# A change to a kernel

A Trainium2 kernel in raw Bass. Each change is traced through the code before it is run; then its result is given, and at the end why.

## The inputs

The reference program's inputs, by name, type and shape:

~~~text
x: float32 [4, 512, 256]
ctx_1024: float32 [4, 512, 256]
g_xattn: float32 [2]
g_ffn: float32 [2]
L0_ffn_gate_w: float32 [32, 256]
L0_ffn_expert_gate: float32 [32, 128, 256]
L0_ffn_expert_up: float32 [32, 128, 256]
L0_ffn_expert_down: float32 [32, 256, 128]
L0_ffn_shared_gate_w: float32 [128, 256]
L0_ffn_shared_up_w: float32 [128, 256]
L0_ffn_shared_down_w: float32 [256, 128]
L1_xattn_w_sim: float32 [768]
L1_xattn_b_sim: float32 [1]
L1_xattn_W_qv: float32 [1024, 256]
L1_xattn_b_qv: float32 [256]
L1_ffn_gate_w: float32 [8, 256]
L1_ffn_gate_bias: float32 [8]
L1_ffn_w1: float32 [8, 256, 256]
L1_ffn_w3: float32 [8, 256, 256]
L1_ffn_w2: float32 [8, 256, 256]
L1_ffn_sw1: float32 [512, 256]
L1_ffn_sw3: float32 [512, 256]
L1_ffn_sw2: float32 [256, 512]
~~~

## The kernel

This version passes the check below. Parts that the changes do not touch are left out, as marked.

~~~python
from contextlib import ExitStack
import concourse.bass as bass
from concourse import mybir
P = 128
BATCH, SEQ, DIM = 4, 512, 256
TOKENS = BATCH * SEQ
TILES = TOKENS // P
TPB = SEQ // P
CH = DIM // P
HEADS, HD = 16, 16
PAIRS = HEADS // 2
BAND = 64
WIN = P + 2 * BAND
# ... lines 14 to 23 left out
WCOLS = 2 * CH * FF + DIM
E0, TOP0, GROUPS0, TOPG0 = 32, 8, 8, 4
E1, TOP1 = 8, 2
SH0, SH1 = 1, 4
# ... lines 28 to 34 stand in the diff
ALU = mybir.AluOpType
ACT = mybir.ActivationFunctionType
AX_X = mybir.AxisListType.X
F32 = mybir.dt.float32
# ... lines 39 to 43 left out
RMAX = bass.bass_isa.ReduceOp.max
RADD = bass.bass_isa.ReduceOp.add
# ... lines 46 to 49 left out
def gated_xattn_moe_kernel(nc, x_in, kt_in, v_in, ctx_in, ctxt_in, consts_in, gates_in, rw0_in, w0_in,
                           wsim_in, w1row_in, bsim_in, wqv_in, bqv_in, rw1_in, rbias1_in, w1_in, out):
    ctx = ExitStack()
    with ctx:
        def sb(name, shape, dt, scope=ctx):
            return scope.enter_context(nc.sbuf_tensor(name, shape, dt))
        def sem(name):
            return ctx.enter_context(nc.semaphore(name))
        bank = [ctx.enter_context(nc.psum_tensor(f"bank{i}", [P, 512], F32)) for i in range(8)]
        x = sb("x", [P, TILES, DIM], F32)
# ... lines 60 to 62 left out
        band_f32 = consts[:, P + 2:P + 2 + TPB * WIN]
# ... lines 64 to 70 left out
        rows = [nc.dram_tensor(f"token_rows{L}", (TOKENS, ROW[L]), F32).ap() for L in range(2)]
        ybuf = [nc.dram_tensor(f"slot_rows{L}", (BLOCKS[L] * SLOTS, DIM), F32).ap() for L in range(2)]
# ... lines 73 to 78 left out
        vraw = sb("vraw", [P, 2, 5, DIM], F32, a0)
        band = sb("band", [P, TILES, WIN], BF16, a0)
        identb = sb("identb", [P, P], BF16, a0)
        qf = sb("qf", [P, 2, DIM], F32, a0)
# ... lines 83 to 93 left out
        xn = sb("xn", [P, TILES, DIM], F32)
        rraw = sb("rraw", [P, CH, E0], F32)
        rwhl = sb("rwhl", [P, CH, 2 * E0], F32R)
        rbias = sb("rbias", [P, E1], F32)
        iota_lo = band_f32[:, 2 * DIM:4 * DIM].bitcast(F16).rearrange("p (a j) -> p a j", j=8)
        iota_col = sb("iota_col", [P, BLOCKS[0], 8], F16)
        token_id = sb("token_id", [P, TILES], F32)
        thresholds = sb("thresholds", [P, 16], F32)
        part_id = sb("part_id", [P, 1], F32)
# ... lines 103 to 109 stand in the diff
        xl = sb("xl", [P, CH, TOKENS], F32R, dense)
        dense.close()
        xgt = sb("xgt", [P, 3, CH * P], F32, rt)
        ssil = sb("ssil", [P, 2, P], F32, rt)
        shid = sb("shid", [P, 2, P], F32, rt)
        sht = sb("sht", [P, 2, P], F32, rt)
        ysb = sb("ysb", [P, Y_RING, 2, DIM], F32, rt)
        yg1 = sb("yg1", [P, Y_TILES, TOP1, DIM], F32, rt)
        sb("tail_of_xl", [P, 8192 - 3 * CH * P - 6 * P - 2 * Y_RING * DIM - Y_TILES * TOP1 * DIM], F32, rt)
# ... lines 119 to 122 left out
        hid = sb("hid", [P, 2, 512], F32, rt)
        hidh = sb("hidh", [P, 2, 512], F32R, rt)
        hidl = sb("hidl", [P, 2, 512], F32R, rt)
        cw = sb("cw", [P, TILES, E0], F32, rt)
# ... lines 127 to 132 stand in the diff
        posn = sb("posn", [P, TILES, 8], F32, rt)
        slot_lo = sb("slot_lo", [P, TILES, 8], U32, rt)
        slot_hi = sb("slot_hi", [P, TILES, 8], U32, rt)
        posl = sb("posl", [P, TILES, 8], F16, rt)
# ... lines 137 to 141 left out
        diag = sb("diag", [E0, E0], F32, rt)
        incl = sb("incl", [E0, 1], F32, rt)
        started = sb("started", [E0, BLOCKS[0]], BF16, rt)
        row_e = sb("row_e", [1, BLOCKS[0]], F32, rt)
        expert = sb("expert", [1, BLOCKS[0]], I32, rt)
        wslot = sb("wslot", [1, BLOCKS[0]], I32, rt)
        needed = sb("needed", [1, BLOCKS[0]], I32, rt)
        freed = sb("freed", [1, E0], I32, rt)
        xg = sb("xg", [P, XG_RING, ROW[0]], F32, rt)
        sw = sb("sw", [P, W_RING, WCOLS], F32, rt)
        lgt = sb("lgt", [E0, 2, SEQ], F32, rt)
        lg = sb("lg", [P, TILES, E0], F32, rt)
        sc = sb("sc", [P, TILES, E0], F32, rt)
        msc = sb("msc", [P, TILES, E0], F32, rt)
        rep = sb("rep", [P, TILES, E0], F32, rt)
        selw = sb("selw", [P, TILES, E0], F32, rt)
# ... lines 158 to 166 left out
        yg0 = sb("yg0", [P, Y_TILES, TOP0, DIM], F32, a1)
        craw = sb("craw", [P, 2, CH, SEQ], F32, a1)
        traw = sb("traw", [P, 2, TPB, DIM], F32, a1)
# ... lines 170 to 175 left out
        wqv = sb("wqv", [P, 4 * CH, DIM], F32, a1)
# ... lines 177 to 201 left out
        s_x = [sem(f"x_loaded{b}") for b in range(BATCH)]
# ... lines 203 to 218 left out
        s_tq = s_xt = sem("q_or_slots_transposed")
# ... lines 220 to 232 left out
        LEFT = {
# ... lines 234 to 245 left out
            "cw": 1,
# ... lines 247 to 259 left out
            "hots": 16,
            "hotf": 15,
            "tab": 1,
            "idx": 1,
# ... lines 264 to 270 stand in the diff
            def __init__(self, n):
                self.n = {k: n * v for k, v in LEFT.items()}
                self.rs = sem(f"route_step{n}")
                self.wload = [sem(f"w_loaded_{i}_{n}") for i in range(2)]
# ... lines 275 to 286 left out
                self.cw = own["cw"]
# ... lines 288 to 306 left out
                self.exp = own["exp"]
                self.rows = own["rows"]
        moe = [Moe(0), Moe(1)]
# ... lines 310 to 312 left out
            "one")}
        s_out = sem("out_stored")
        s_tabs = sem("tables_filled")
        s_xtl = sem("slots_copied")
# ... lines 317 to 326 stand in the diff
        Q_TURN = (2, 4)
        def s_bank(k, par):
            return bank[TURN_BANKS[(10 * par + S_TURN[k]) % 4]]
        def q_bank(h, par):
            return bank[TURN_BANKS[(10 * par + Q_TURN[h]) % 4]]
        def bank_free(pe, t, turn):
            tt, before = (t, turn - 4) if turn >= 4 else (t - 1, turn + 6)
            if isinstance(tt, int) and (tt < 0 or (tt + 1 >= TILES and before in Q_TURN)):
                return
            if before in Q_TURN:
                pe.wait_ge(s_qst, 2 * (tt + 1) + Q_TURN.index(before) + 1)
            else:
                pe.wait_ge(s_p, 8 * tt + S_TURN.index(before) + 1)
# ... lines 340 to 345 left out
        def attention_tensor(pe):
# ... lines 347 to 349 left out
            def step(t, k, par, last):
                u = 8 * t + k
                if not last:
# ... lines 353 to 361 left out
                    if isinstance(t, int):
                        msk = band[:, t:t + 1, :].broadcast_to([P, 2, WIN])
                    else:
                        msk = band[:, bass.ds(t, 1), :].broadcast_to([P, 2, WIN])
# ... lines 366 to 383 left out
                if late(u, 5):
                    kk = (k - 5) % PAIRS
                    tt = t if k >= 5 else t - 1
                    pe.wait_ge(s_ptl, u - 4)
                    if kk == 0 or kk == 4:
                        if late(tt, 1):
                            pe.wait_ge(s_o, 2 * (2 * (tt - 1) + kk // 4 + 1))
# ... lines 391 to 413 left out
            pe.wait_ge(s_band, BATCH)
# ... lines 415 to 423 left out
        def q_stack(act, t, h, src):
# ... lines 425 to 427 left out
            nc.scalar.activation(qst[:, 4 * h:4 * h + 4, :], src[:, :].rearrange("p (a b) -> p a b", a=4),
                                 ACT.Copy).then_inc(s_qst, 1)
# ... lines 430 to 432 left out
        def k_hi(s):
# ... lines 434 to 437 left out
            nc.scalar.activation(parts[:, 0], raw, ACT.Copy).then_inc(s_khi, 1)
# ... lines 439 to 444 left out
        def v_act(g, j):
# ... lines 446 to 449 left out
            nc.scalar.activation(v_part(g, j), v_raw(g), ACT.Copy).then_inc(s_va, 1)
# ... lines 451 to 458 left out
        def attention_scalar(act):
# ... lines 460 to 466 left out
            def step(t, k, par, last):
                u = 8 * t + k
                if late(u, 3) and not (isinstance(u, int) and u - 3 >= UNITS):
# ... lines 470 to 472 left out
                    nc.scalar.activation(pth[:, (k + 1) % 4], bank[2 + (k + 1) % 2][:, :].rearrange("p (a b) -> p a b", a=2),
                                         ACT.Copy).then_inc(s_pth, 1)
# ... lines 475 to 503 left out
        def attention_vector(dve):
            def q_norm(t, par):
# ... lines 506 to 511 left out
                nc.vector.tensor_scalar(qf[:, par:par + 1], xt, mean, rs, ALU.subtract, ALU.mult).then_inc(s_qn, 1)
                xt = xt.rearrange("p t (a b) -> p (t a) b", a=PAIRS).unsqueeze(2).broadcast_to([P, PAIRS, 2, 32])
                nc.vector.tensor_scalar(qn[:, par, :, 0:2], xt, mean, rs, ALU.subtract, ALU.mult).then_inc(s_qn, 1)
# ... lines 515 to 518 left out
            def o_sum(t, h):
# ... lines 520 to 525 left out
                nc.vector.tensor_reduce(osum[:, h], ov[:, :, 0:3 * HD].rearrange("p a (c d) -> p a d c", c=3),
                                        AX_X, ALU.add).then_inc(s_o, 1)
# ... lines 528 to 532 left out
            nc.vector.tensor_copy(band[:, 0:TPB, :], band_f32.rearrange("p (t w) -> p t w", t=TPB)).then_inc(s_band, 1)
# ... lines 534 to 536 left out
            def step(t, k, par, last):
                u = 8 * t + k
                if not last:
                    dve.wait_ge(s_s, u + 1)
                    nc.vector.tensor_reduce(nmax[:, k % 4, :], s_bank(k, par)[:, :].rearrange("p (a b) -> p a b", a=2),
                                            AX_X, ALU.max, negate=True).then_inc(s_nm, 1)
# ... lines 543 to 561 left out
            dve.wait_ge(s_lnp[0], 2 * BATCH)
# ... lines 563 to 574 left out
        def attention_pool(pool):
# ... lines 576 to 581 left out
            def q_mask(t, par, h):
# ... lines 583 to 586 left out
                for hh in range(2):
                    m = head_mask[:, hh:hh + 1].unsqueeze(2).broadcast_to([P, 4, P])
                    nc.gpsimd.tensor_tensor(qm[:, par, hh, pairs], f32(qst[:, pairs, :]), m, ALU.mult).then_inc(s_qm, 1)
            def x_update(t, h):
                n = 2 * t + h
                pool.wait_ge(s_o, 2 * n + 2)
                nc.gpsimd.tensor_tensor(rdeng[:, h, :], rden[:, h, :], tg[:, 0:1].broadcast_to([P, PAIRS]),
                                        ALU.mult).then_inc(s_rr, 1)
                pool.wait_ge(s_rr, n + 1)
                nc.gpsimd.tensor_tensor(osum[:, h], osum[:, h],
                                        rdeng[:, h, :].unsqueeze(2).broadcast_to([P, PAIRS, HD]),
                                        ALU.mult).then_inc(s_os, 1)
# ... lines 599 to 603 left out
                nc.gpsimd.tensor_tensor(xt, xt, osum[:, h].rearrange("p a b -> p (a b)"), ALU.add).then_inc(s_xa, 1)
# ... lines 605 to 628 left out
            for b in range(1, BATCH):
                nc.gpsimd.tensor_copy(band[:, TPB * b:TPB * b + TPB, :],
                                      band_f32.rearrange("p (t w) -> p t w", t=TPB)).then_inc(s_band, 1)
# ... lines 632 to 654 left out
        def ln_rsqrt(pool, n, b):
            ts = slice(TPB * b, TPB * b + TPB)
            pool.wait_ge(s_ln[n], 2 * b + 2)
            nc.gpsimd.tensor_scalar(varp[:, ts], meanvar[:, ts, 1], EPS, None, ALU.add).then_inc(s_lnp[n], 1)
            pool.wait_ge(s_lnp[n], 2 * b + 1)
            nc.gpsimd.tensor_tensor(rstd[:, ts], varp[:, ts], minus_half[:, :], ALU.pow).then_inc(s_lnp[n], 1)
# ... lines 661 to 676 left out
        def x_high(act, m, b):
            for c in range(CH):
                act.wait_ge(m.tr, m.n["tr"] + 2 * b + c + 1)
                nc.scalar.activation(xh[:, c, b * SEQ:(b + 1) * SEQ], bank[X_BANKS[b][c]][:, :],
                                     ACT.Copy).then_inc(m.xh, 1)
        def x_low(dve, m, b):
            for c in range(CH):
                dve.wait_ge(m.xh, m.n["xh"] + 2 * b + c + 1)
                cols = slice(b * SEQ, (b + 1) * SEQ)
                nc.vector.tensor_tensor(xl[:, c, cols], bank[X_BANKS[b][c]][:, :], f32(xh[:, c, cols]),
                                        ALU.subtract).then_inc(m.xl, 1)
        def moe_tensor(pe, L, m, nb):
            ne = (E0, E1)[L]
            top = (TOP0, TOP1)[L]
            cols = BLOCKS[L]
# ... lines 692 to 730 left out
            def down(v, b, par):
                vp = b % 2
                if v == 1:
                    pe.wait_ge(m.xl, m.n["xl"] + 2 * BATCH)
# ... lines 735 to 814 left out
        def sparse_tensor(pe, L, m):
            first, blocks, halves = FIRST[L], BLOCKS[L], 1 + L
            slot = {}
            def slots_transposed(i):
                pe.wait_ge(s_xg[(first + i) % XG_RING], 16 * ((first + i) // XG_RING + 1))
                if i >= 2:
                    pe.wait_ge(s_xtl, first + i - 1)
# ... lines 822 to 824 left out
                mm.then_inc(s_xt, 1)
            def gate_up(k):
                i, u = k // halves, k % halves
                pe.wait_ge(s_xtl, first + i + 1)
                if k >= 2:
                    pe.wait_ge(s_sh, UNITS + first + k - 1)
# ... lines 831 to 835 left out
            def hidden_transposed(k):
                pe.wait_ge(s_sh, UNITS + first + k + 1)
                if k >= 2:
                    pe.wait_ge(s_hte, UNITS + first + k - 1)
                pe.transpose(bank[4 + k % 2][:, 0:P], shid[:, k % 2, :], ident).then_inc(s_ht, 1)
            def down(k):
                i, u = k // halves, k % halves
                pe.wait_ge(s_hte, UNITS + first + k + 1)
                if u == 0 and i >= 2:
                    pe.wait_ge(s_sye, first + i - 1)
                pe.matmul(bank[6 + i % 2][:, 0:DIM], sht[:, k % 2, :], sw[:, bass.ds(slot[i] + u, 1), 2 * CH * FF:WCOLS],
                          start=(u == 0), stop=(u == halves - 1)).then_inc(s_sy, 1)
            pe.wait_ge(m.exp, m.n["exp"] + 1)
# ... lines 849 to 853 left out
            for k in range(blocks * halves):
                i = k // halves
                if k % halves == 0:
                    slot[i] = pe.value_load(wslot[0:1, i:i + 1], min_val=0, max_val=W_RING - halves)
                    if L == 1:
                        pe.wait_ge(s_sw, pe.value_load(needed[0:1, i:i + 1], min_val=16, max_val=16 * (E0 + 2 * E1)))
# ... lines 860 to 869 left out
        def moe_scalar(act, L, m, nb, route):
            ne = (E0, E1)[L]
            def weights_hi(e, par, loaded):
# ... lines 873 to 875 left out
                nc.scalar.activation(wh[:, par], wraw[:, par], ACT.Copy).then_inc(m.whi, 1)
            def logits_copy(b):
# ... lines 878 to 880 left out
                nc.scalar.activation(lgt[0:ne, b % 2, :], bank[4][0:ne, :], ACT.Copy).then_inc(m.ltc, 1)
# ... lines 882 to 887 left out
            def hidden_hi(v, b):
# ... lines 889 to 892 left out
                nc.scalar.activation(hidh[:, vp], hid[:, vp], ACT.Copy).then_inc(m.hh, 1)
# ... lines 894 to 896 left out
            def hots_by_token(tiles):
                top = (TOP0, TOP1)[L]
                for t in tiles:
# ... lines 900 to 902 left out
                    nc.scalar.activation(hot_tok[:, t % 2, :, 0:top], hot_lo[:, t % 2, :, 0:top], ACT.Copy,
                                         scale=token_id[:, t:t + 1]).then_inc(m.hots, 1)
# ... lines 905 to 907 left out
            nc.scalar.activation(rwhl[:, :, 0:ne], rraw[:, :, 0:ne], ACT.Copy).then_inc(m.rhi, 1)
# ... lines 909 to 933 left out
        def sparse_scalar(act, L, m):
            first, blocks, halves = FIRST[L], BLOCKS[L], 1 + L
            def silu(k):
                act.wait_ge(s_sgate, UNITS + first + k + 1)
# ... lines 938 to 950 stand in the diff
                to = ybuf[L][2 * q * SLOTS:(2 * q + n) * SLOTS, :].rearrange("(h p) c -> p h c", p=P)
                qq = PFIRST[L] + q
                act.dma_start(to, ysb[:, qq % Y_RING, 0:n, :]).then_inc(s_yst[qq % Y_RING], 16)
            act.wait_ge(m.exp, m.n["exp"] + 1)
# ... lines 955 to 968 stand in the diff
            n = 1 + 2 * L
            ne = (E0, E1)[L]
            ranked, weights, hots, indices = tables
            def add(v):
# ... lines 973 to 976 left out
                for j in range(TPB):
                    t = TPB * b + j
                    op = nc.vector.scalar_tensor_tensor(
                        out=x[:, t, :], in0=bank[6 + j // 2][:, (j % 2) * DIM:(j % 2 + 1) * DIM],
                        scalar=tg[:, 2 + L:3 + L], in1=x[:, t, :], op0=ALU.mult, op1=ALU.add)
                op.then_inc(m.acc, 1)
            def hidden(v):
# ... lines 984 to 988 left out
                nc.vector.tensor_tensor(hid[:, vp], sil[:, vp], bank[2 + vp][:, :], ALU.mult).then_inc(m.h, 1)
# ... lines 990 to 1026 left out
            else:
# ... lines 1028 to 1030 left out
                for v in range(3, 4 * nb):
# ... lines 1032 to 1036 left out
                    add(v - 1)
# ... lines 1038 to 1043 left out
                add(4 * nb - 1)
        def sparse_vector(dve, L, m):
            first, blocks, halves = FIRST[L], BLOCKS[L], 1 + L
            def slots_copied(i):
                if L == 0:
                    dve.wait_ge(s_sw, dve.value_load(needed[0:1, i:i + 1], min_val=16, max_val=16 * E0))
                dve.wait_ge(s_xt, 2 * TILES + first + i + 1)
                if i >= 3:
                    dve.wait_ge(s_sgate, UNITS + first + halves * (i - 2))
                nc.vector.tensor_copy(xgt[:, i % 3, :], bank[i % 2][:, 0:CH * P]).then_inc(s_xtl, 1)
            def hidden(k):
                dve.wait_ge(s_ssil, UNITS + first + k + 1)
                if k >= 2:
                    dve.wait_ge(s_ht, UNITS + first + k - 1)
                nc.vector.tensor_tensor(shid[:, k % 2, :], ssil[:, k % 2, :], bank[2 + k % 2][:, FF:2 * FF],
                                        ALU.mult).then_inc(s_sh, 1)
            def hidden_copied(k):
                dve.wait_ge(s_ht, UNITS + first + k + 1)
                if k >= 2:
                    dve.wait_ge(s_sy, UNITS + first + k - 1)
                nc.vector.tensor_copy(sht[:, k % 2, :], bank[4 + k % 2][:, 0:P]).then_inc(s_hte, 1)
            dve.wait_ge(m.exp, m.n["exp"] + 1)
            slots_copied(0)
            slots_copied(1)
            for k in range(blocks * halves):
                i = k // halves
                if k % halves == 0 and i + 2 < blocks:
                    slots_copied(i + 2)
# ... lines 1072 to 1077 stand in the diff
                pool.wait_ge(m.whi, m.n["whi"] + e + 1)
                nc.gpsimd.tensor_tensor(wl[:, par], wraw[:, par], f32(wh[:, par]), ALU.subtract).then_inc(m.wlo, 1)
            def tables():
                pool.wait_ge(s_pv, UNITS)
                nc.gpsimd.iota(iota_lo[:, :, :], [[1, P], [0, 8]], base=0, channel_multiplier=0,
# ... lines 1083 to 1102 left out
                if v == 7:
                    low(2, 0)
                pool.wait_ge(m.hh, m.n["hh"] + v + 1)
                nc.gpsimd.tensor_tensor(hidl[:, v % 2], hid[:, v % 2], f32(hidh[:, v % 2]), ALU.subtract).then_inc(m.hl, 1)
# ... lines 1107 to 1118 stand in the diff
        def y_slots_stored(pool, L, m):
            for r in range(Y_RING):
                pool.wait_ge(s_yst[r], 64 + 16 * len(range(r, PFIRST[L] + PAIRED[L], Y_RING)))
# ... lines 1122 to 1160 stand in the diff
                if e >= 2:
                    sp.wait_ge(m.wlo, m.n["wlo"] + e - 1)
                sp.dma_start(wraw[:, e % 2], w_in[e]).then_inc(m.wload[e % 2], 16)
            load(0)
            if nb > 1:
                load(1)
            by_token = rows[L].rearrange("(t p) c -> p t c", p=P)
            for b in range(BATCH):
                ts = slice(TPB * b, TPB * b + TPB)
                sp.wait_ge(m.xn, m.n["xn"] + b + 1)
                sp.dma_start(by_token[:, ts, 0:DIM], xn[:, ts, :]).then_inc(m.rows, 16)
            for e in range(2, nb):
# ... lines 1173 to 1181 stand in the diff
            sp.dma_start(sw[:, v % W_RING], w_in[(SH0, SH1)[L] + v]).then_inc(s_sw, 16)
        def sparse_sync(sp, L, m, w_in):
            sp.wait_ge(m.exp, m.n["exp"] + 1)
            halves = 1 + L
            for e in range((E0, E1)[L] - W_RING // halves):
                sp.wait_ge(s_sy, sp.value_load(freed[0:1, e:e + 1], min_val=UNITS + 1, max_val=UNITS + FIRST[L] + halves * BLOCKS[L]))
                for v in range(halves * e + W_RING, halves * (e + 1) + W_RING):
# ... lines 1189 to 1209 left out
        def take_logits(dve, m, ne):
            dve.wait_ge(m.lg, m.n["lg"] + BATCH)
# ... lines 1212 to 1214 left out
        def over_experts(v, n):
            return v.unsqueeze(2).broadcast_to([P, TILES, n])
        def ranks_to_slots(dve, m, link, L, chosen):
            ne = (E0, E1)[L]
            dve.wait_ge(m.rank, m.n["rank"] + 1)
            link(nc.vector.tensor_tensor(more[:, 0:ne, :], bank[5][:, 0:ne].unsqueeze(2).broadcast_to([P, ne, 16]),
                                         thresholds[:, :].unsqueeze(1).broadcast_to([P, ne, 16]), ALU.is_gt))
            link(nc.vector.memset(scan[:, :, 0:16], 0.0))
            link(nc.vector.tensor_reduce(base[:, 0:ne], more[:, 0:ne, :], AX_X, ALU.add))
# ... lines 1224 to 1226 left out
            while step < ne:
                link(nc.vector.tensor_tensor(scan[:, 1 - at, 16:16 + ne], scan[:, at, 16:16 + ne],
                                             scan[:, at, 16 - step:16 + ne - step], ALU.add))
                step, at = 2 * step, 1 - at
            link(nc.vector.tensor_tensor(base[:, 0:ne], scan[:, at, 16:16 + ne], nblk[:, 0:ne], ALU.subtract))
            link(nc.vector.tensor_scalar(base[:, 0:ne], base[:, 0:ne], float(SLOTS), 1.0, ALU.mult, ALU.add))
            link(nc.vector.tensor_tensor(pos[:, :, 0:ne], bank[4][:, 0:TILES * ne].rearrange("p (t e) -> p t e", t=TILES),
                                         base[:, 0:ne].unsqueeze(1).broadcast_to([P, TILES, ne]), ALU.add))
            link(nc.vector.tensor_tensor(pos[:, :, 0:ne], pos[:, :, 0:ne], chosen, ALU.mult))
            for t in range(TILES):
                op = nc.vector.max(posn[:, t, :], pos[:, t, 0:ne])
            link(op)
            link(nc.vector.tensor_scalar(slot_of[:, :, :], posn[:, :, :], -1.0, 0.0, ALU.add, ALU.max))
            nc.vector.tensor_scalar(slot_lo[:, :, :], slot_of[:, :, :], P - 1, None, ALU.bitwise_and)
# ... lines 1241 to 1246 stand in the diff
                if t >= 2:
                    dve.wait_ge(m.hotf, m.n["hotf"] + t - 1)
                nc.vector.tensor_tensor(hot_lo[:, t % 2, :, 0:top], iota_lo[:, :, 0:top],
                                        posl[:, t:t + 1, 0:top].broadcast_to([P, P, top]), ALU.is_equal)
                op = nc.vector.tensor_tensor(hot_hi[:, t % 2, 0:cols, 0:top], iota_col[:, 0:cols, 0:top],
                                             posh[:, t:t + 1, 0:top].broadcast_to([P, cols, top]), ALU.is_equal)
                op.then_inc(m.hot, 1)
        def gather_lists(dve, m, link, L):
            ne, cols = (E0, E1)[L], BLOCKS[L]
            at = {32: 1, 8: 1}[ne]
            halves = 1 + L
            link(nc.vector.tensor_tensor(diag[0:ne, 0:ne], scan[0:ne, at, 16:16 + ne], ident[0:ne, 0:ne], ALU.mult))
            link(nc.vector.tensor_reduce(incl[0:ne, :], diag[0:ne, 0:ne], AX_X, ALU.add))
            nc.vector.tensor_scalar(started[0:ne, 0:cols], iota_col[0:ne, 0:cols, 0], incl[0:ne, 0:1], None,
                                    ALU.is_ge).then_inc(m.bexp, 1)
            nc.vector.tensor_scalar(freed[0:1, 0:ne], scan[0:1, at, 16:16 + ne], float(halves), float(UNITS + FIRST[L]),
                                    ALU.mult, ALU.add)
            dve.wait_ge(m.tab, m.n["tab"] + 1)
            nc.vector.tensor_copy(gather_idx[:, 0:cols], bank[5][:, P:P + cols]).then_inc(m.idx, 1)
            dve.wait_ge(m.brow, m.n["brow"] + 1)
# ... lines 1267 to 1274 stand in the diff
            def first():
                take_logits(dve, m, E0)
            def groups():
                dve.wait_ge(m.ra, m.n["ra"] + 1)
                link(nc.vector.tensor_reduce(gs[:, :, :], sg, AX_X, ALU.add))
            def candidates():
                link(nc.vector.tensor_tensor(msc[:, :, :].rearrange("p t (g k) -> p t g k", g=GROUPS0), sg,
                                             cmp[:, :, :].unsqueeze(3).broadcast_to([P, TILES, GROUPS0, E0 // GROUPS0]),
                                             ALU.mult))
# ... lines 1284 to 1295 left out
            def weights():
                link(nc.vector.tensor_tensor(selw[:, :, :], selw[:, :, :], msc[:, :, :], ALU.mult))
                link(nc.vector.tensor_reduce(rsum[:, :], selw[:, :, :], AX_X, ALU.add))
                link(nc.vector.tensor_scalar(rsum[:, :], rsum[:, :], 1e-12, None, ALU.max))
                link(nc.vector.reciprocal(rrec[:, :], rsum[:, :]))
                link(nc.vector.tensor_scalar(rrec[:, :], rrec[:, :], tg[:, 2:3], None, ALU.mult))
                nc.vector.tensor_tensor(cw[:, :, :], selw[:, :, :], over_experts(rrec[:, :], E0), ALU.mult).then_inc(m.cw, 1)
# ... lines 1303 to 1306 left out
            return first, (groups, *mark_largest(link, TOPG0), candidates, chosen), (ranked, weights, hots, indices)
# ... lines 1308 to 1310 left out
        def route1_vector(dve, m):
            link = Chain(dve, m.rs)
            def first():
                take_logits(dve, m, E1)
# ... lines 1315 to 1324 left out
            def marked():
                mark()
                nc.vector.tensor_copy(mask[:, :, 0:E1], cmp[:, :, :]).then_inc(m.mask, 1)
            def ranked():
                ranks_to_slots(dve, m, link, 1, cmp[:, :, :])
            def weights():
                link(nc.vector.tensor_tensor(selw[:, :, 0:E1], cmp[:, :, :], sc[:, :, 0:E1], ALU.mult))
                nc.vector.tensor_scalar(cw[:, :, 0:E1], selw[:, :, 0:E1], tg[:, 3:4], None, ALU.mult).then_inc(m.cw, 1)
# ... lines 1333 to 1337 left out
        def route1_scalar(act, m):
            act.wait_ge(m.rs, 2)
            nc.scalar.activation(rep[:, :, 0:E1], msc[:, :, 0:E1], ACT.Exp).then_inc(m.ra, 1)
        def sync_a1(sp):
            sp.wait_ge(s_sye, BLOCKS[0])
            for b in range(BATCH):
# ... lines 1344 to 1349 left out
                if b == 0:
                    sp.dma_start(rraw[:, :, 0:E1], rw1_in).then_inc(moe[1].rload, 16)
                    sp.dma_start(rbias[:, :], rbias1_in.broadcast_to([P, E1])).then_inc(moe[1].rload, 16)
        def parameters_a1(sp):
            sp.dma_start(wsim[:, :, :], wsim_in).then_inc(A["par"], 16)
            sp.dma_start(w1row[:, :], w1row_in.broadcast_to([P, DIM])).then_inc(A["par"], 16)
            sp.dma_start(bsim[:, :], bsim_in.broadcast_to([P, 1])).then_inc(A["par"], 16)
            sp.dma_start(bqv1[:, :], bqv_in).then_inc(A["par"], 16)
            sp.dma_start(wqv[:, :, :], wqv_in).then_inc(A["wq"], 16)
        def tensor_a1(pe):
# ... lines 1360 to 1424 left out
            for b in range(BATCH):
# ... lines 1426 to 1430 left out
                if b == BATCH - 1:
                    pe.wait_ge(A["hbc"], BATCH)
# ... lines 1433 to 1435 left out
        def scalar_a1(act):
            def encoder(b):
                for c in range(CH):
                    act.wait_ge(A["tr"], 2 * b + c + 1)
                    nc.scalar.activation(enc[:, c, :], bank[2 + c][:, :], ACT.Copy).then_inc(A["enc"], 1)
# ... lines 1441 to 1449 left out
            def probs_copied(b):
                for jc in range(TPB):
                    act.wait_ge(A["pt"], 4 * b + jc + 1)
                    nc.scalar.activation(p1t[:, jc, :], bank[4 + jc % 2][:, :], ACT.Copy).then_inc(A["pth"], 1)
            def attended_copied(b):
                for c in range(CH):
                    act.wait_ge(A["hq"], 2 * b + c + 1)
                    nc.scalar.activation(hq[:, c, :], bank[6 + c][:, :], ACT.Copy).then_inc(A["hqh"], 1)
# ... lines 1458 to 1466 left out
        def vector_a1(dve):
# ... lines 1468 to 1476 left out
            def encoder(b):
                for c in range(CH):
                    dve.wait_ge(A["enc"], 2 * b + c + 1)
                    nc.vector.tensor_scalar(aenc[:, c, :], bank[2 + c][:, :], wsim[:, 1, c:c + 1], wsim[:, 0, c:c + 1],
                                            ALU.mult, ALU.add).then_inc(A["a"], 1)
# ... lines 1482 to 1485 left out
            def normalised(b, j):
# ... lines 1487 to 1489 left out
                nc.vector.tensor_scalar(prob1[:, j, :], prob1[:, j, :], rd1[:, j:j + 1], None,
                                        ALU.mult).then_inc(A["pn"], 1)
            def row_maxima(b):
# ... lines 1493 to 1498 left out
                nc.vector.tensor_reduce(mx1[:, :], msim[:, :], AX_X, ALU.max).then_inc(A["mx"], 1)
            def negated_maximum(b):
                dve.wait_ge(A["gmx"], b + 1)
                nc.vector.tensor_scalar(ngmx1[:, :], gmx1[:, :], -1.0, None, ALU.mult).then_inc(A["ngmx"], 1)
            def row_softmax(b):
# ... lines 1504 to 1506 left out
                nc.vector.tensor_scalar(batt[:, :], eb[:, :], ebr[:, 0:1], None, ALU.mult).then_inc(A["batt"], 1)
            def products(b):
                for c in range(CH):
                    dve.wait_ge(A["hqh"], 2 * b + c + 1)
                    nc.vector.tensor_tensor(prod[:, c, :], enc[:, c, :], bank[6 + c][:, :],
                                            ALU.mult).then_inc(A["prod"], 1)
# ... lines 1513 to 1520 left out
            def residual(b):
                for j in (0, 2, 1, 3):
# ... lines 1523 to 1525 left out
                    nc.vector.scalar_tensor_tensor(out=x[:, t, :], in0=bank[4 + j % 2][:, (j // 2) * DIM:(j // 2 + 1) * DIM], scalar=tg[:, 1:2],
                                                   in1=x[:, t, :], op0=ALU.mult, op1=ALU.add).then_inc(A["x"], 1)
# ... lines 1528 to 1595 left out
        def _(sp):
# ... lines 1597 to 1619 left out
            sp.dma_start(band_f32, consts_in[:, P + 2:]).then_inc(s_bandf, 16)
            load_values(0)
            sp.dma_start(gates[:, :], gates_in.broadcast_to([P, 4])).then_inc(s_gates, 16)
# ... lines 1623 to 1633 left out
            for L, (nb, w_in) in enumerate(((SH0, w0_in), (SH1, w1_in))):
                m = moe[L]
# ... lines 1636 to 1641 left out
                moe_sync(sp, L, m, nb, w_in)
                sparse_sync(sp, L, m, w_in)
                if L == 0:
                    sp.wait_ge(s_sye, BLOCKS[0])
# ... lines 1646 to 1652 stand in the diff
        def _(pe):
            attention_tensor(pe)
            moe_tensor(pe, 0, moe[0], SH0)
            sparse_tensor(pe, 0, moe[0])
            tensor_a1(pe)
            moe_tensor(pe, 1, moe[1], SH1)
            sparse_tensor(pe, 1, moe[1])
        @block.scalar
        def _(act):
            attention_scalar(act)
            moe_scalar(act, 0, moe[0], SH0, route0_scalar)
            sparse_scalar(act, 0, moe[0])
            for r in range(Y_RING):
                act.wait_ge(s_yst[r], 64 + 16 * len(range(r, PFIRST[0] + PAIRED[0], Y_RING)))
            scalar_a1(act)
            moe_scalar(act, 1, moe[1], SH1, route1_scalar)
            sparse_scalar(act, 1, moe[1])
        @block.vector
        def _(dve):
# ... lines 1672 to 1678 stand in the diff
            sparse_vector(dve, 1, moe[1])
            for t in range(0, TILES, 2):
                y_pair_added(dve, 1, t)
        @block.gpsimd
        def _(pool):
            attention_pool(pool)
            moe_pool(pool, 0, moe[0], SH0)
            sparse_pool(pool, 0, moe[0])
            y_slots_stored(pool, 0, moe[0])
            pool_a1(pool)
            moe_pool(pool, 1, moe[1], SH1)
            sparse_pool(pool, 1, moe[1])
            y_slots_stored(pool, 1, moe[1])
            for t in range(TILES):
                y_gathered(pool, 1, t)
def _weights(gate, up, down):
    import numpy as np
    def cols(w):
        return w.T.reshape(CH, P, FF).transpose(1, 0, 2).reshape(P, CH * FF)
    return [np.concatenate([cols(gate[s:s + FF]), cols(up[s:s + FF]), down[:, s:s + FF].T], axis=1)
            for s in range(0, gate.shape[0], FF)]
def kernel(**inputs):
# ... lines 1701 to 1706 left out
    def by_tile(v):
        return v.reshape(-1, P, DIM).transpose(1, 0, 2)
    def by_chunk(w):
        return w.reshape(-1, P, w.shape[1]).transpose(1, 0, 2)
    tokens = a["ctx_1024"].reshape(TOKENS, DIM)
    padded = np.pad(tokens, ((BAND, BAND), (0, 0)))
    kt = padded.T.reshape(4, 2, 32, KCOLS).transpose(0, 2, 1, 3).reshape(P, 2, KCOLS)
    rows, keys = np.arange(P)[:, None], np.arange(WIN)[None, :]
    band = np.abs(keys - BAND - rows) <= BAND
# ... lines 1716 to 1738 left out
~~~

## The check

Each version is built for the chip and then run in the instruction-level simulator with its race detector on. The run must end, and the outputs must be finite and agree with the reference within bounds. A version can fail by a data race, a semaphore race, a deadlock, NaN or inf, wrong values, a read of memory that it has not written, or a refusal by the build. The simulator fills memory that was never written with NaN and refuses most reads of bytes that still belong to an earlier tile.

## Change 1, to the kernel above

~~~diff
--- before.py
+++ after.py
@@ -28,7 +28,7 @@
 SLOTS = P
 BLOCKS = ((TOKENS * TOP0 - E0) // SLOTS + E0, (TOKENS * TOP1 - E1) // SLOTS + E1)
 PAIRED = (-(-BLOCKS[0] // 2), -(-BLOCKS[1] // 2))
-ROW = (DIM + E0, DIM + E1)
+ROW = (DIM, DIM)
 Y_TILES = 4
 XG_RING, Y_RING, W_RING = 8, 3, 4
 FIRST, PFIRST = (0, BLOCKS[0]), (0, PAIRED[0])
@@ -103,7 +103,7 @@
         before = sb("before", [P, P], BF16)
         ones = sb("ones", [P, P], BF16)
         slot_of = sb("slot_of", [P, TILES, 8], U32)
-        ysum = band_f32[:, 0:2 * DIM].rearrange("p (a d) -> p a d", a=2)
+        gate_of = sb("gate_of", [P, TILES, 8], F32)
         rt = ExitStack()
         dense = ExitStack()
         xh = sb("xh", [P, CH, TOKENS], F32R, dense)
@@ -127,6 +127,7 @@
         mask = sb("mask", [P, TILES, E0], BF16, rt)
         pos = sb("pos", [P, TILES, E0], F32, rt)
         more = sb("more", [P, E0, 16], F32, rt)
+        same = sb("same", [P, 2 * 8 * E0], F32, rt)
         nblk = sb("nblk", [P, E0], F32, rt)
         scan = sb("scan", [P, 2, 16 + E0], F32, rt)
         base = sb("base", [P, E0], F32, rt)
@@ -264,7 +265,7 @@
             "bexp": 1,
             "brow": 1,
             "exp": 1,
-            "rows": 80,
+            "rows": 64,
         }
         own = {n: sem("moe_" + n) for n in LEFT}
         class Moe:
@@ -317,10 +318,9 @@
         s_sye = sem("s_y_scaled")
         s_sw = sem("expert_loaded")
         s_xg = [sem(f"gathered_{i}_") for i in range(XG_RING)]
+        s_gate = sem("gates_by_slot")
         s_yg = [sem(f"y_gathered_{i}_") for i in range(Y_TILES)]
-        s_ytree = sem("y_tree")
-        s_ysum = sem("y_summed")
-        s_yadd = sem("y_sum_added")
+        s_yadd = sem("y_gated_added")
         block = ctx.enter_context(nc.Block())
         TURN_BANKS = (0, 1, 4, 5)
         S_TURN = (0, 1, 3, 5, 6, 7, 8, 9)
@@ -938,13 +938,13 @@
                 if k >= 2:
                     act.wait_ge(s_sh, UNITS + first + k - 1)
                 nc.scalar.activation(ssil[:, k % 2, :], bank[2 + k % 2][:, 0:FF], ACT.Silu).then_inc(s_ssil, 1)
-            def y_scaled(i, e):
+            def y_copied(i):
                 q = PFIRST[L] + i // 2
                 act.wait_ge(s_sy, UNITS + first + halves * (i + 1))
                 if i % 2 == 0 and q >= Y_RING:
                     act.wait_ge(s_yst[q % Y_RING], 64 + 16 * (q // Y_RING))
-                nc.scalar.activation(ysb[:, q % Y_RING, i % 2, :], bank[6 + i % 2][:, 0:DIM], ACT.Copy,
-                                     scale=xg[:, (first + i) % XG_RING, bass.ds(DIM + e, 1)]).then_inc(s_sye, 1)
+                nc.scalar.activation(ysb[:, q % Y_RING, i % 2, :], bank[6 + i % 2][:, 0:DIM],
+                                     ACT.Copy).then_inc(s_sye, 1)
             def store(q):
                 n = min(2, blocks - 2 * q)
                 act.wait_ge(s_sye, first + 2 * q + n)
@@ -955,14 +955,12 @@
             for k in range(blocks * halves + 2):
                 i = (k - 2) // halves
                 scaled = k >= 2 and (k - 2) % halves == halves - 1
-                if scaled:
-                    e = act.value_load(expert[0:1, i:i + 1], min_val=0, max_val=(E0, E1)[L] - 1)
                 if k < blocks * halves:
                     silu(k)
                 if scaled:
                     if i % 2 == 0 and i:
                         store(i // 2 - 1)
-                    y_scaled(i, e)
+                    y_copied(i)
             for q in range((blocks - 1) // 2, PAIRED[L]):
                 store(q)
         def moe_vector(dve, L, m, nb, first, routing, tables):
@@ -1072,6 +1070,10 @@
                 if k:
                     hidden_copied(k - 1)
                 hidden(k)
+                if k % halves == 0 and 0 <= i - 4 < (3 * TILES // 2, 3)[L]:
+                    if i == 4:
+                        dve.wait_ge(m.cw, m.n["cw"] + 1)
+                    gates_of_slots(dve, L, i - 4)
             hidden_copied(blocks * halves - 1)
         def moe_pool(pool, L, m, nb):
             def low(e, par):
@@ -1107,12 +1109,12 @@
             if nb > 3:
                 low(3, 1)
         def sparse_pool(pool, L, m):
-            pool.wait_ge(m.rows, m.n["rows"] + 16 * (BATCH + 1))
+            pool.wait_ge(m.rows, m.n["rows"] + 16 * BATCH)
             pool.wait_ge(m.idx, m.n["idx"] + 1)
             first = FIRST[L]
             for i in range(BLOCKS[L]):
                 if i >= XG_RING:
-                    pool.wait_ge(s_sye, first + i - XG_RING + 1)
+                    pool.wait_ge(s_xt, 2 * TILES + first + i - XG_RING + 1)
                 nc.gpsimd.indirect_dma_start(
                     xg[:, (first + i) % XG_RING, 0:ROW[L]], None, rows[L],
                     bass.IndirectOffsetOnAxis(gather_idx[:, i:i + 1], 0)).then_inc(s_xg[(first + i) % XG_RING], 16)
@@ -1122,39 +1124,27 @@
             pool.wait_ge(m.acc, m.n["acc"] + 4 * (SH0, SH1)[L])
         def y_gathered(pool, L, t, first=0, last=TOP0):
             yg = (yg0, yg1)[L]
-            if t >= Y_TILES and first == 0:
-                pool.wait_ge(s_ysum, TILES * L + t - Y_TILES + 1)
-            for j in range(first, min(last, (TOP0, TOP1)[L])):
+            top, was = (TOP0, TOP1)[L], t - Y_TILES
+            for j in range(first, min(last, top)):
+                if t >= Y_TILES:
+                    pool.wait_ge(s_yadd, TOP0 * TILES * L + top * (was - was % 2) + 2 * j + was % 2 + 1)
                 nc.gpsimd.indirect_dma_start(
                     yg[:, t % Y_TILES, j, :], None, ybuf[L],
                     bass.IndirectOffsetOnAxis(slot_of[:, t, j:j + 1], 0)).then_inc(s_yg[t % Y_TILES], 16)
         def y_pair_added(dve, L, t):
             top, yg = (TOP0, TOP1)[L], (yg0, yg1)[L]
-            n = top
-            while n > 2:
-                n //= 2
+            before_L = TOP0 * TILES * L
+            for j in range(top):
                 for tt in (t, t + 1):
                     q = tt % Y_TILES
-                    if 2 * n == top:
+                    if j == 0:
                         dve.wait_ge(s_yg[q], 16 * (TOP0 * TILES // Y_TILES * L + top * (tt // Y_TILES + 1)))
                     else:
-                        dve.wait_ge(s_ytree, 2 * t + tt - t + 1)
-                    nc.vector.tensor_tensor(yg[:, q, 0:n, :], yg[:, q, 0:n, :], yg[:, q, n:2 * n, :],
-                                            ALU.add).then_inc(s_ytree, 1)
-            for tt in (t, t + 1):
-                q = tt % Y_TILES
-                if L == 0:
-                    dve.wait_ge(s_ytree, 2 * t + 2 + tt - t + 1)
-                else:
-                    dve.wait_ge(s_yg[q], 16 * (TOP0 * TILES // Y_TILES + top * (tt // Y_TILES + 1)))
-                if tt >= 2:
-                    dve.wait_ge(s_yadd, TILES * L + tt - 1)
-                nc.vector.tensor_tensor(ysum[:, tt % 2, :], yg[:, q, 0, :], yg[:, q, 1, :], ALU.add).then_inc(s_ysum, 1)
-            for tt in (t, t + 1):
-                dve.wait_ge(s_ysum, TILES * L + tt + 1)
-                nc.vector.tensor_tensor(x[:, tt, :], x[:, tt, :], ysum[:, tt % 2, :], ALU.add).then_inc(s_yadd, 1)
+                        dve.wait_ge(s_yadd, before_L + top * t + 2 * j - 1 + tt - t)
+                    nc.vector.scalar_tensor_tensor(out=x[:, tt, :], in0=yg[:, q, j, :], scalar=gate_of[:, tt, j:j + 1],
+                                                   in1=x[:, tt, :], op0=ALU.mult, op1=ALU.add).then_inc(s_yadd, 1)
         def stats_of_summed(dve, b):
-            dve.wait_ge(s_yadd, TPB * (b + 1))
+            dve.wait_ge(s_yadd, TOP0 * TPB * (b + 1))
             ln_stats(dve, 2, b)
         def moe_sync(sp, L, m, nb, w_in):
             def load(e):
@@ -1173,9 +1163,6 @@
                 load(e)
             for v in range(W_RING):
                 expert_load(sp, L, w_in, v)
-            sp.wait_ge(m.cw, m.n["cw"] + 1)
-            ne = (E0, E1)[L]
-            sp.dma_start(by_token[:, :, DIM:DIM + ne], cw[:, :, 0:ne]).then_inc(m.rows, 16)
         def expert_load(sp, L, w_in, v):
             if v:
                 sp.wait_ge(s_sw, 16 * (E0 * L + v))
@@ -1241,6 +1228,22 @@
             link(nc.vector.tensor_scalar(slot_hi[:, :, :], slot_of[:, :, :], 7, None, ALU.logical_shift_right))
             nc.vector.tensor_copy(posl[:, :, :], slot_lo[:, :, :])
             link(nc.vector.tensor_copy(posh[:, :, :], slot_hi[:, :, :]))
+        def gates_of_slots(dve, L, n):
+            ne, top, group = (E0, E1)[L], (TOP0, TOP1)[L], (2, TILES)[L]
+            ts = slice(group * (n // 3), group * (n // 3) + group)
+            grid = same[:, 0:group * top * ne].rearrange("p (t j e) -> p t j e", t=group, j=top)
+            shape = [P, group, top, ne]
+            before_n = 3 * TILES // 2 * L + n
+            if n:
+                dve.wait_ge(s_gate, before_n)
+            if n % 3 == 0:
+                op = nc.vector.tensor_tensor(grid, pos[:, ts, 0:ne].unsqueeze(2).broadcast_to(shape),
+                                             posn[:, ts, 0:top].unsqueeze(3).broadcast_to(shape), ALU.is_equal)
+            elif n % 3 == 1:
+                op = nc.vector.tensor_tensor(grid, grid, cw[:, ts, 0:ne].unsqueeze(2).broadcast_to(shape), ALU.mult)
+            else:
+                op = nc.vector.tensor_reduce(gate_of[:, ts, 0:top], grid, AX_X, ALU.add)
+            op.then_inc(s_gate, 1)
         def one_hots(dve, m, L, tiles):
             top, cols = (TOP0, TOP1)[L], BLOCKS[L]
             for t in tiles:
@@ -1267,8 +1270,8 @@
             link(nc.vector.tensor_scalar(row_e[:, 0:cols], bank[4][0:1, 0:cols], float(ne - 1), None, ALU.min))
             nc.vector.tensor_scalar(needed[:, 0:cols], row_e[:, 0:cols], 16.0 * halves, 16.0 * (halves + E0 * L), ALU.mult, ALU.add)
             link(nc.vector.tensor_scalar(expert[:, 0:cols], row_e[:, 0:cols], float(halves), None, ALU.mult))
-            link(nc.vector.tensor_scalar(wslot[:, 0:cols], expert[:, 0:cols], W_RING - 1, None, ALU.bitwise_and))
-            nc.vector.tensor_copy(expert[:, 0:cols], row_e[:, 0:cols]).then_inc(m.exp, 1)
+            nc.vector.tensor_scalar(wslot[:, 0:cols], expert[:, 0:cols], W_RING - 1, None,
+                                    ALU.bitwise_and).then_inc(m.exp, 1)
         def route0_vector(dve, m):
             link = Chain(dve, m.rs)
             sg = sc[:, :, :].rearrange("p t (g k) -> p t g k", g=GROUPS0)
@@ -1646,7 +1649,7 @@
                     parameters_a1(sp)
                     sync_a1(sp)
             for b in range(BATCH):
-                sp.wait_ge(s_yadd, TILES + TPB * (b + 1))
+                sp.wait_ge(s_yadd, TOP0 * TILES + TOP1 * TPB * (b + 1))
                 sp.dma_start(out[:, b * TPB:(b + 1) * TPB, :], x[:, b * TPB:(b + 1) * TPB, :]).then_inc(s_out, 16)
             sp.wait_ge(s_out, 16 * BATCH)
         @block.tensor
@@ -1672,7 +1675,7 @@
             attention_vector(dve)
             moe_vector(dve, 0, moe[0], SH0, *route0_vector(dve, moe[0]))
             sparse_vector(dve, 0, moe[0])
-            dve.wait_ge(moe[0].rows, moe[0].n["rows"] + 16 * (BATCH + 1))
+            dve.wait_ge(moe[0].rows, moe[0].n["rows"] + 16 * BATCH)
             vector_a1(dve)
             dve.wait_ge(A["x"], TILES)
             moe_vector(dve, 1, moe[1], SH1, *route1_vector(dve, moe[1]))
~~~

### Trace

1. Hunks in order.
 - `ROW` drops to (256, 256), which shrinks `token_rows` and `xg`.
 - `ysum` (an alias in `band_f32`) goes; `gate_of` [P,16,8] F32 and `same` [P,512] F32 arrive.
 - `LEFT["rows"]` goes from 80 to 64; `s_ytree` and `s_ysum` go; `s_gate` arrives.
 - `y_scaled` becomes `y_copied`, with no per-slot scale and no `expert` register.
 - `sparse_vector` gains `gates_of_slots` calls.
 - `sparse_pool` waits rows + 64, and recycles `xg` on `s_xt`.
 - `y_gathered` and `y_pair_added` use `s_yadd` with new counts; `stats_of_summed` and the output wait are rescaled.
 - `moe_sync` loses the `cw` wait and the `cw` store.
 - `m.exp` is now incremented by the `wslot` instruction.

2. Rows counting. Each layer issues four `then_inc(m.rows, 16)`, which is 64. Layer 0 waits 0 + 64; layer 1 starts at `n["rows"]` = 64 and waits 128. The DVE wait after sparse 0 is 64, so all `xn` reads by those DMAs end before `xn` is rewritten. The removed SP wait on `m.cw` guarded only the removed store of `cw`. The reader of `cw` is now DVE, covered in step 4.

3. `xg` reuse. Who still reads `xg`? The old ACT scale operand is gone, leaving the transposes. `slots_copied(i)` waits `s_xt` for 2*TILES+first+i+1, so that value marks block i transposed. The gather at i=8 waits 32+first+1, block 0; at i=158 it waits 32+151, block 150. That is the previous occupant of the slot in both cases. Does `s_xg` mix two rounds? PE waits 16*(round+1) before the transpose, and the next gather follows that transpose, so only one DMA per slot is in flight. In layer 1 the first eight gathers have no ring wait, but they need layer 1's `m.idx`, which is reached long after layer 0's last transpose.

4. `gates_of_slots`, layer 0: BLOCKS[0] = 16352//128+32 = 159, halves 1, so i=4..27 gives n=0..23. Groups of two tiles: n=0,1,2 use tiles 0:2; n=21..23 use 14:16. All eight groups are written. Layer 1: BLOCKS[1] = 4088//128+8 = 39, n=0..2 with all sixteen tiles, only where `k % halves == 0`.
 Values: `pos` is zero for unchosen experts and at least 1 for chosen ones, because `base` adds 1.0. `posn` holds the row's largest `pos` values copied exactly, and positions differ by expert. `is_equal` therefore marks one expert per j, the product with `cw` leaves its gate, and the sum puts it in `gate_of`. `slot_of` comes from the same `posn`, so j agrees.
 Nothing printed overwrites `pos`, `posn` or `cw` during the sparse phase.

5. Ordering inside it. `cw` is covered at i=4 by the `m.cw` wait; `pos` and `posn` were linked. Each n>0 waits `before_n`: n=1 waits 1, n=3 waits 3 (the reduce has read `same`), n=23 waits 23. Layer 1 has before_n = 24+n, so n=1 waits 25, n=2 waits 26. Layer 1's n=0 has no `s_gate` wait: does it race with layer 0's reduce at n=23? Later DVE results (`s_hte` of blocks 28 to 158) feed PE, ACT, the stores and the y gathers, and DVE waits for those gathers before layer 1. This closes through the completion chain.

6. Operand legality. [P,2,8,32] is a partition plus three free dims, with zero-step broadcasts. The passing `candidates` has the same rank and a broadcast last dim in `tensor_tensor`. `same[:, 0:512]` fits layer 0 exactly; layer 1 uses 16*2*8 = 256. The reduce leaves [P,2,8] or [P,16,2], matching `gate_of`. The new `scalar_tensor_tensor` has two F32 SBUF tensors and a [P,1] F32 scalar, all from partition 0. The Trainium skill describes a quadrant hang for two SBUF inputs in different quadrants; these share quadrant 0.

7. Is the final `gate_of` read before its write lands? `y_pair_added` has no `s_gate` wait, and the skill says a same-engine read-after-write on the Vector engine needs a semaphore. The j=0 instruction waits `s_yg`; its gathers wait `y_slots_stored`, which needs every `s_yst`, hence `s_sye` and `s_sy`, hence `s_hte` from DVE instructions well after n=23. The DVE queue is strict FIFO, so that completion follows the reduce. The printed chain orders it. The earlier `x` writes by `add` are likewise ordered by `m.acc` in `y_slots_stored`.

8. `s_yadd` in layer 0. Pair t=0: counts 1,2 for j=0, 3,4 for j=1, up to 16. For j=1, tt=0 waits 0+2-1 = 1, and tt=1 waits 2, each the previous addition to that tile. The last pair t=14, j=7, tt=15 waits 112+14-1+1 = 126, which is (j=6, tt=15). The total is 128. Layer 1, t=2, j=1, tt=2: 128+4+2-1 = 133, the first instruction of that pair. Correct.

9. Gather recycling. t=4, j=0: was=0, waits 1, exactly that addition. t=5, j=7: was=1, waits 14+1+1 = 16. t=15, j=7: was=11, pair base 10, waits 80+14+1+1 = 96, the last of that pair. Layer 1, t=4, j=1 waits 128+0+2+0+1 = 131, index 2 of pair 0. Could new increments meet DVE's `s_yg` wait early? The first addition for a tile comes after its full `s_yg` wait, and every recycling gather follows such an addition. No mixing.
 Can pool and DVE block each other? The additions need only the pair's own gathers. The old `s_ysum` came from the same call, so the dependency is not longer. Pool_a1's call order is in left-out lines.

10. Consumers. `stats_of_summed` waits 32(b+1), two pairs of 16 per batch. The output waits 128+8(b+1), two pairs of 4. The finals are 128 and 160, both reached. Left-out lines that might name a removed semaphore cannot be checked.

11. `y_copied` keeps its `s_sy` and `s_yst` waits and its bank 6+i%2. Since `expert` is linked before the `bitwise_and`, the `wslot` read is ordered, and `m.exp` on the last writer covers `needed` and `freed`, issued earlier on the same FIFO queue. The gate is now applied after the down projection and copy, which is the same product up to rounding. Slots without a token are never named by `slot_of`.

12. Space. Growth is 512 + 2048 bytes, less 8*32*4 = 1024 from `xg`, so +1536 per partition; the total cannot be formed from the printed lines. Buffers after `slot_of` move, but `same` is first used in the sparse phase and `gate_of` shares no bytes with the `rt` and `a1` buffers.

13. Weighing: no printed line yields a race, a short count or a wrong gate. The riskiest access is the read of `gate_of` in `y_pair_added` without an `s_gate` wait, closed by `dve.wait_ge(s_yg[q], ...)` behind `y_slots_stored`. What remains is unseen space and left-out lines. The forecast is that it will pass.

Verdict before the run: it passes the check (chance of passing: 82 in 100).

### Result

The version passed the check. It also gave the right result on a Trainium2 chip.

## Why change 1 passed

A near version failed with a data race:

~~~text
RaceCondition: Single-core race (core 0)
WRITE(wqv) without proper synchronization with prior op READ(posn) which is DVE instruction #1104, but this WRITE is only synchronized with DVE instructions through #1103. The current op is SDMA packets on HWDGE queue of SP (qSPDynamicHW) engines 0,1,2,3,4,5,6,7,8,9,10,11,12,13,14,15 (#104 on engine 0).
Prior Instruction I-20335 : DVE TensorTensor wait:S[moe_cw]>=1 out=[dt.float32@same_set:[[2048, 128], [1, 2048]]] in=[dt.float32@pos_set:[[512, 128], [32, 8], [0, 8], [1, 32]], dt.float32@posn_set:[[128, 128], [1, 64], [0, 32]]] op=AluOpType.is_equal  update:S[gates_by_slot]++1
[cut]
~~~

From that version to this one (the hunks that bear on the fault; 2 others are left out):

~~~diff
--- before.py
+++ after.py
@@ -1071,6 +1071,9 @@
                     hidden_copied(k - 1)
                 hidden(k)
+                if k % halves == 0 and 0 <= i - 4 < (3 * TILES // 2, 3)[L]:
+                    if i == 4:
+                        dve.wait_ge(m.cw, m.n["cw"] + 1)
+                    gates_of_slots(dve, L, i - 4)
             hidden_copied(blocks * halves - 1)
-            gates_of_slots(dve, m, L)
         def moe_pool(pool, L, m, nb):
             def low(e, par):
@@ -1225,20 +1229,20 @@
             nc.vector.tensor_copy(posl[:, :, :], slot_lo[:, :, :])
             link(nc.vector.tensor_copy(posh[:, :, :], slot_hi[:, :, :]))
-        def gates_of_slots(dve, m, L):
-            ne, top, half = (E0, E1)[L], (TOP0, TOP1)[L], TILES // 2
-            dve.wait_ge(m.cw, m.n["cw"] + 1)
-            for a in (0, half):
-                n = 3 * (a // half)
-                ts = slice(a, a + half)
-                grid = same[:, :, 0:top, 0:ne]
-                nc.vector.tensor_tensor(grid, pos[:, ts, 0:ne].unsqueeze(2).broadcast_to([P, half, top, ne]),
-                                        posn[:, ts, 0:top].unsqueeze(3).broadcast_to([P, half, top, ne]),
-                                        ALU.is_equal).then_inc(s_gate, 1)
-                dve.wait_ge(s_gate, 6 * L + n + 1)
-                nc.vector.tensor_tensor(grid, grid, cw[:, ts, 0:ne].unsqueeze(2).broadcast_to([P, half, top, ne]),
-                                        ALU.mult).then_inc(s_gate, 1)
-                dve.wait_ge(s_gate, 6 * L + n + 2)
-                nc.vector.tensor_reduce(gate_of[:, ts, 0:top], grid, AX_X, ALU.add).then_inc(s_gate, 1)
-                dve.wait_ge(s_gate, 6 * L + n + 3)
+        def gates_of_slots(dve, L, n):
+            ne, top, group = (E0, E1)[L], (TOP0, TOP1)[L], (2, TILES)[L]
+            ts = slice(group * (n // 3), group * (n // 3) + group)
+            grid = same[:, 0:group * top * ne].rearrange("p (t j e) -> p t j e", t=group, j=top)
+            shape = [P, group, top, ne]
+            before_n = 3 * TILES // 2 * L + n
+            if n:
+                dve.wait_ge(s_gate, before_n)
+            if n % 3 == 0:
+                op = nc.vector.tensor_tensor(grid, pos[:, ts, 0:ne].unsqueeze(2).broadcast_to(shape),
+                                             posn[:, ts, 0:top].unsqueeze(3).broadcast_to(shape), ALU.is_equal)
+            elif n % 3 == 1:
+                op = nc.vector.tensor_tensor(grid, grid, cw[:, ts, 0:ne].unsqueeze(2).broadcast_to(shape), ALU.mult)
+            else:
+                op = nc.vector.tensor_reduce(gate_of[:, ts, 0:top], grid, AX_X, ALU.add)
+            op.then_inc(s_gate, 1)
         def one_hots(dve, m, L, tiles):
             top, cols = (TOP0, TOP1)[L], BLOCKS[L]
~~~

The easiest break is at the end of layer 0's sparse phase. SP runs `sp.wait_ge(s_sye, BLOCKS[0])`, then `parameters_a1`, whose `sp.dma_start(wqv[:, :, :], wqv_in)` writes, in the near version, bytes that `posn` also occupies, as that version's message shows.

That version called `gates_of_slots(dve, m, L)` after the final `hidden_copied`. Its first `is_equal`, DVE #1104, read `pos` and `posn`, and nothing SP waited on came after it. The wait covered DVE only through #1103, likely that final `hidden_copied`.

Here the work is cut into single instructions at i = 4 to 27 (n = 0 to 23). The n = 23 reduce is followed by `hidden_copied(27)` and later ones, up to block 158. SP's wait for 159 on `s_sye` needs `s_sy` for block 158, which needs that block's `s_hte`, from a DVE instruction behind all 24 gate instructions. The last `posn` read, n = 21 at i = 25, is therefore covered.

The rule that failed the near version comes from its message: a DMA write must be synchronized past the last DVE read of the same bytes. The Trainium skill's strict FIFO for VectorE supports letting one later DVE increment stand for the earlier instructions. The chip run also gave the right result.

The trace in hindsight. The recounted blocks (159 and 39), waits (126, 133, 96, 131) and growth (+1536 bytes) hold.

Step 7 holds: the chain `s_yst`, `s_sye`, `s_sy`, `s_hte` behind n = 23 is, from `s_sye` on, the same chain that orders SP's `wqv` load behind the last `posn` read. The trace used it only for `gate_of` and the layer 1 restart. Step 4 looked for overwriters only "during the sparse phase" and did not follow the SP loads after it, so the risk that the near version's message shows was not named.

Step 5's claim that DVE waits for the gathers before layer 1 rests partly on left-out lines, as do the call order in step 9 and the total in step 12. The pass settles space, leftover removed names and the call order for the build and simulator.

To carry over. When reads are added to buffers whose space a later phase reloads by DMA, find the semaphore value that releases the reload and check that some increment behind it comes after the last new read; work placed after the final signalling instruction is not covered.
